# A change to a kernel

A Trainium2 kernel in raw Bass for eight cores. Each change is traced through the code before it is run; then its result is given, and at the end why.

## The inputs

From the reference program:

~~~python
kernel_name = 'mk_hybrid_d1_jaxref_1024_317c5b'
~~~

The reference program's inputs, by name, type and shape, before any split over the cores:

~~~text
L0_attn_a_x: float32 [8, 2048, 1024]
L0_attn_a_q_proj_weight: float32 [1024, 1024]
L0_attn_a_k_proj_weight: float32 [1024, 1024]
L0_attn_a_v_proj_weight: float32 [1024, 1024]
L0_attn_a_o_proj_weight: float32 [1024, 1024]
L0_attn_b_Wq: float32 [1024, 1024]
L0_attn_b_Wv: float32 [1024, 1024]
L0_attn_b_Wg: float32 [1024, 1024]
L0_attn_b_Wo: float32 [1024, 1024]
L0_attn_b_beta: float32 [16]
L0_attn_b_ln_gamma: float32 [1024]
L0_attn_b_ln_beta: float32 [1024]
L0_ffn_gw1: float32 [256, 1024]
L0_ffn_gb1: float32 [256]
L0_ffn_gw2: float32 [8, 256]
L0_ffn_gb2: float32 [8]
L0_ffn_qWm: float32 [1024, 1024]
L0_ffn_qU: float32 [8, 1024, 16]
L0_ffn_qS: float32 [8, 16]
L0_ffn_qV: float32 [8, 16, 1024]
L0_ffn_qb: float32 [1024]
L0_ffn_kWm: float32 [1024, 1024]
L0_ffn_kU: float32 [8, 1024, 16]
L0_ffn_kS: float32 [8, 16]
L0_ffn_kV: float32 [8, 16, 1024]
L0_ffn_kb: float32 [1024]
L0_ffn_vWm: float32 [1024, 1024]
L0_ffn_vU: float32 [8, 1024, 16]
L0_ffn_vS: float32 [8, 16]
L0_ffn_vV: float32 [8, 16, 1024]
L0_ffn_vb: float32 [1024]
L0_ffn_oWm: float32 [1024, 1024]
L0_ffn_oU: float32 [8, 1024, 16]
L0_ffn_oS: float32 [8, 16]
L0_ffn_oV: float32 [8, 16, 1024]
L0_ffn_ob: float32 [1024]
~~~

## The kernel

This version passes the check below. Parts that the changes do not touch are left out, as marked.

~~~python
import numpy as np
import ml_dtypes
import concourse.bass as bass
import concourse.mybir as mybir
from concourse.bass_utils import run_bass_kernel_spmd
F32 = mybir.dt.float32
BF16 = mybir.dt.bfloat16
AF = mybir.ActivationFunctionType
ALU = mybir.AluOpType
AX = mybir.AxisListType
D = 1024
T = 2048
ND = 8
NT = 16
NP = 8
DH = 64
CH = 512
EPS = 1e-5
ASCALE = float(DH) ** -0.5
NRING = 6
FFN = ("f1", "f2")
class Grp:
    def __init__(self, kind, L, args, n, w, by="v", source=None):
        self.kind, self.L, self.args = kind, L, args
        self.n, self.w, self.by, self.source = n, w, by, source
        self.done_k = None
        self.f = self.rel = self.bank = None
        self.before = None
class Cyc:
    def __init__(self, g, tk, last):
        self.g, self.tk, self.last = g, tk, last
        self.tiles = []
        self.pv = self.dn = None
class Att:
    def __init__(self, L, h, p, n):
        self.L, self.h, self.p = L, h, p
        self.n = n
        self.gi = None
class Plan:
    def __init__(self):
        self.steps = []
        self.at = {}
# ... lines 43 to 51 left out
        self.norms = []
    def step(self, *a):
        self.steps.append(a)
    def count(self, name, key=None, n=1):
        self.cnt[name] = self.cnt.get(name, 0) + n
        if key is not None:
            self.at[key] = self.cnt[name]
        return self.cnt[name]
    def delay(self, d, key, *a):
        self.later.append((self.tick + d, key, a))
    def flush(self, upto=None, key=None):
        keep = []
        for due, k, a in self.later:
            if (upto is not None and due <= upto) or (key is not None and k == key):
                self.special(a)
            else:
                keep.append((due, k, a))
        self.later = keep
    def special(self, a):
# ... lines 71 to 75 left out
        if a[0] == "ln2":
            L, t = a[1:]
            if L in ("a", "b"):
                self.count("pr", ("pr", L, t))
                self.step("pr", L, t)
            if t + 3 < NT:
                self.xl(L, t + 3)
    def advance(self):
        self.tick += 1
        self.flush(upto=self.tick)
    def begin(self, grp):
        bank = self.banks[self.turn % len(self.banks)]
        self.turn += 1
        grp.bank = bank
        grp.before = self.bank_user.get(bank)
        self.bank_user[bank] = grp
        self.nf += 1
        grp.f = self.nf
        self.at[("f", grp.kind, grp.L) + grp.args] = grp.f
    def atoms(self, grp, i0, i1):
        if i0 == 0:
            if grp.kind == "T":
                self.flush(key=("ln", grp.L, grp.args[0]))
            self.begin(grp)
        self.step("F", grp, i0, i1)
        if i1 == grp.n:
            if grp.by == "v":
                self.nv += 1
                grp.rel = self.nv
                self.at[("v", grp.kind, grp.L) + grp.args] = grp.rel
            else:
                self.na += 1
                grp.rel = self.na
                self.at[("a", grp.kind, grp.L) + grp.args] = grp.rel
            self.step("fe", grp)
            self.after(grp)
    def after(self, grp):
        L, k, a = grp.L, grp.kind, grp.args
        if k == "K":
            self.count("sq", ("sqk", L) + a)
# ... lines 116 to 122 left out
        elif k == "O" and a[1] == 1:
            t = a[0]
            self.step("xs", L, t)
            if L != "f2":
                self.norm(L, t)
            elif t + 3 < NT:
                self.xl(L, t + 3)
        elif k == "EV" and a[1] == 1:
# ... lines 131 to 134 left out
        elif k in ("EK", "EQ") and a[-1] == 1:
            self.raw_next(L, grp.rel)
    def raw_next(self, L, rel):
        if self.raws[L]:
            self.step("rl", L, self.raws[L].pop(0), "evicted", rel)
    def xl(self, L, t):
        if L in FFN:
            self.count("ob", ("ob", L, t))
        self.step("xl", L, t)
    def norm(self, L, t):
        self.count("ln1", ("ln1", L, t))
        self.step("ln1", L, t)
        self.delay(1, ("ln", L, t), "rs", L, t)
        self.delay(2, ("ln", L, t), "ln2", L, t)
    def dense(self, items):
        for it in items:
            if isinstance(it, Grp):
                self.atoms(it, 0, it.n)
                self.advance()
            else:
                self.do(it)
    def do(self, st):
        self.step(*st)
    def snap(self):
        return (self.nf, self.nv, self.na)
def build_plan():
    P = Plan()
    def o_items(L, tiles, by="v"):
        out = []
        for i, t in enumerate(tiles):
            if t == 0:
                out += [("xl", L, x) for x in range(3)]
            out.append(Grp("O", L, (t, 0), ND, 1.0))
            if L != "f2" and i > 1:
                out.append(Grp("T", L, (tiles[i - 2],), ND, 0.35, by))
            out.append(Grp("O", L, (t, 1), ND, 1.0))
        if L != "f2":
            out += [Grp("T", L, (x,), ND, 0.35, by) for x in tiles[-2:]]
        return out
    def f_pre(L):
        done = ("f", "Q", "a", 1, NP - 1, 1) if L == "f1" else ("f", "bg", "b", 3, 7)
        for key in ("Uv", "Uk", "Uq", ("V", 6), ("V", 7)):
            P.step("rl", L, key, "projected", done)
        P.step("vb", L, done)
    def kq_items(L, h, p, k_ch):
        out = []
        ek, eq = [], []
        if L in FFN:
            if k_ch and p + 1 < NP:
                ek = [Grp("EK", L, (p + 1, i), 4, 0.35) for i in range(2)]
# ... lines 185 to 193 left out
        nq = Grp("NQ", L, (h, p), 2, 1.0, source=qs[1])
        for g in nk + [nq]:
            P.at[("nid", g.kind, L) + g.args] = len(P.norms)
            P.norms.append(g)
        if len(ks) == 4:
            out += ks[:3] + [nk[0], ks[3]] + ek[:1] + [qs[0]] + ek[1:] + [nk[1], qs[1], nq] + eq
        elif len(ks) == 2:
            out += ks + [qs[0], nk[0], qs[1], nq]
        else:
            out += qs + [nq] + eq
        return out
    def do(st):
        if st[0] == "xl":
            P.xl(st[1], st[2])
        elif st[0] == "wl":
            P.count("wl" + st[2], st)
            P.step("wl", st)
        elif st[0] == "f_pre":
            f_pre(st[1])
        else:
            P.step(*st)
    P.do = do
    def needs(g):
        k, L, a = g.kind, g.L, g.args
        if k in ("K", "Q") and L in FFN:
            return [("E" + k, L) + ((a[0], 1) if k == "K" else (a[0], a[1], 1))]
        if k == "K" and a[1] >= 2 or k == "Q" and a[0] == 1:
            return [("T", "x", NT - 1)]
        if k == "EK":
            return [("K", L, a[0] - 1, 3)]
        if k == "EQ":
            return [("Q", L, 0, NP - 1, 1) if a[:2] == (1, 0) else ("Q", L, a[0], a[1] - 1, 1)]
        if k == "V":
            return [("T", "x", a[0])]
        if k == "T" and L != "x":
            return [("O", L, a[0] + 2, 0) if a[0] < 6 else ("O", L, 7, 1)]
        return []
    def attention(L, h, jobs):
        P.banks, P.turn = [7], 0
        P.step("att_on", P.nv, P.na)
        if h == 1:
            P.at[("base", L)] = P.nf
        causal = L == "a"
        cyc = []
        for p in range(NP):
            n = 8 * h + 8 if causal else NT
            g = Att(L, h, p, n)
            P.ng += 1
            g.gi = P.ng
            P.at[("att", L, h, p)] = g.gi
            for tk in range(n):
                c = Cyc(g, tk, tk == n - 1)
                for cl in range(2):
                    j = tk - 8 * h - 4 * cl
                    s = 128 * j if causal and j > 0 else 0
                    if s < CH:
                        P.nt += 1
                        c.tiles.append((cl, s, causal and j >= 0, P.nt))
                P.ncy += 1
                c.pv = P.ncy
                P.at[("cyc", P.nt)] = c
                for (_, _, _, ti) in c.tiles:
                    P.at[("tile", ti)] = c
                cyc.append(c)
        per = len(cyc) // NP
        queue, pre = [], []
        for items, by in jobs:
            for it in items:
                if isinstance(it, Grp):
                    late = 6 if it.kind in ("EK", "EQ") else 0
                    queue.append((it, min(by * per - 2 + late, len(cyc) - 1), (by - 1) * per, pre))
                    pre = []
                else:
                    pre.append(it)
        rest = pre
        wleft = [sum(it.w * it.n for it, b, _, _ in queue if b <= k) for k in range(len(cyc))]
        done_w = 0.0
        credit = 0.0
        cur, ai = None, 0
        def ready(e, k):
            it, early = e[0], e[2]
            if it.kind == "Q" and k < early:
                return False
            if it.source is not None:
                return it.source.done_k is not None and k >= it.source.done_k + 2
            return all(("f",) + key in P.at for key in needs(it))
        def run(e, k, a1):
            nonlocal cur, ai, done_w, credit
            it = e[0]
            if cur is None:
                for st in e[3]:
                    P.do(st)
                cur, ai = e, 0
            P.atoms(it, ai, a1)
            credit -= (a1 - ai) * it.w
            done_w += (a1 - ai) * it.w
            ai = a1
            if ai == it.n:
                it.done_k = k
                queue.remove(e)
                cur, ai = None, 0
        def first(k, small):
            for e in queue:
                if (e[0].n * e[0].w <= 3.0) == small:
                    if not ready(e, k):
                        return None
                    return e
            return None
        def fill(k, wide):
            e = cur
            if e is None and credit > (3.0 if wide else 6.0):
                e = first(k, False)
            if e is None and credit > 0:
                e = first(k, True)
            if e is not None:
                run(e, k, e[0].n)
        def overdue(k):
            while cur is not None or any(e[1] <= k for e in queue):
                e = cur or next(e for e in queue if e[1] <= k)
                run(e, k, e[0].n)
        pend = []
        def close(c):
            P.nd += 1
            for x in pend:
                x.dn = P.nd
            P.step("D", list(pend))
            pend.clear()
            if not c.last:
                return
            if h == 1 and L == "a" and c.g.p < 6:
                P.step("rl", "f1", ("V", c.g.p), "scored", c.pv)
            if h == 1 and L == "f1":
                P.step("bw", c.g.p, c.pv)
            P.flush(key="gn")
            P.step("ge", c.g, c)
            P.count("cx", ("cx", L, h, c.g.p))
            for i in range(10):
                P.delay(1 + i * min(c.g.n - 2, 10) // 10, "gn", "gn", c.g, i)
        def values(k):
            P.step("PV", cyc[k])
            pend.append(cyc[k])
        for k, c in enumerate(cyc):
            P.step("S", c)
            P.step("E", c)
            if any(m for _, _, m, _ in c.tiles):
                for (_, _, m, ti) in c.tiles:
                    if m:
                        P.count("mk", ("mk", ti))
                P.step("mk", c)
            rate = 0.0
            for k2 in range(k, len(cyc)):
                need = wleft[k2] - done_w
                if need > 0:
                    rate = max(rate, need / (k2 - k + 1))
            credit = min(credit, 10.0) + rate
            if k % 2:
                fill(k, True)
            elif k > 0:
                wide = rate > 4.5
                values(k - 2)
                if wide:
                    fill(k, True)
                values(k - 1)
                if not wide:
                    fill(k, False)
                close(cyc[k - 1])
                if wide:
                    fill(k, True)
            if any(e[1] <= k for e in queue):
                overdue(k)
            P.advance()
        values(len(cyc) - 2)
        values(len(cyc) - 1)
        close(cyc[-1])
        P.flush(key="gn")
        overdue(len(cyc))
        for st in rest:
            P.do(st)
    def second_half(L, k_ch):
        out = o_items(L, list(range(8)))
        at_ = [i for i, g in enumerate(out) if isinstance(g, Grp) and g.kind == "O" and g.args[1] == 0]
        jobs = [(kq_items(L, 1, 1, k_ch), 1)]
        if L == "a":
            out.insert(at_[NP - 2], ("f_pre", "f1"))
        for p in range(2, NP):
            jobs.append((out[at_[p - 2] if p > 2 else 0:at_[p - 1]] + kq_items(L, 1, p, k_ch), p))
        jobs.append((out[at_[NP - 2]:], NP))
        attention(L, 1, jobs)
    P.banks, P.turn = [7, 0, 1, 2, 3], 0
    do(("wl", "a", "K", 0, 0))
    do(("wl", "a", "Q", 0, 0))
    for t in range(3):
        P.xl("x", t)
    def do_x(st):
        if st[0] == "norm":
            P.norm("x", st[1])
        else:
            do(st)
    P.do = do_x
    kq = {(g.kind,) + g.args: g for g in kq_items("a", 0, 0, (0, 1)) if isinstance(g, Grp)}
    items = [("norm", 0), ("norm", 1)]
    for t in range(8):
# ... lines 396 to 404 left out
    P.flush(upto=P.tick + 5)
    late = {}
    for t in range(8, NT):
        x = [Grp("T", "x", (8,), ND, 0.35)] if t == 8 else []
        if t < NT - 2:
            x += [("norm", t + 2)]
        if t + 1 < NT:
            x.append(Grp("T", "x", (t + 1,), ND, 0.35))
        late[t] = x + [Grp("V", "a", (t, 0), ND, 1.0), Grp("V", "a", (t, 1), ND, 1.0)]
    jobs = []
    for p in range(2, NP):
        with_p = [8, 9] if p == 2 else [p + 7]
        x = kq_items("a", 0, p, (0, 1))
        for t in with_p:
            x = x[:4] + late[t] + x[4:] if t == with_p[-1] else late[t] + x
        jobs.append((x, p))
    jobs.append((late[NT - 1] + kq_items("a", 1, 0, (2, 3)), NP))
    attention("a", 0, jobs)
    P.flush(upto=P.tick + 5)
    do(("wl", "a", "O", 0, 0))
    second_half("a", (2, 3))
    P.flush(upto=P.tick + 5)
    def o_dense(L, tiles):
        its = o_items(L, tiles, "a")
        for g in its[:4]:
            P.atoms(g, 0, ND - 1)
        for g in its[:4]:
            P.atoms(g, ND - 1, ND)
            P.advance()
        P.dense(its[4:])
        P.flush(upto=P.tick + 5)
    def tail(L):
        P.banks, P.turn = [7, 0, 1, 2, 3], 0
        P.step("att_off", P.nt, P.nv)
        o_dense(L, list(range(8, NT)))
    def ffn(L):
        seq = [x for p in range(NP) for x in (("K", 0, p), ("Q", 0, p))] + [("Q", 1, 0), ("Q", 1, 1)]
        for p in range(1, NP):
            if p + 1 < NP:
                seq.append(("Q", 1, p + 1))
        P.raws[L] = seq
        if L == "f2":
            f_pre(L)
        P.step("f_load", L, P.ncy, P.nd)
# ... lines 449 to 465 left out
        items += [Grp("EQ", L, (0, 0, i), 4, 0.35) for i in range(2)]
        for m in range(NT):
            items += [Grp("V", L, (m, j), ND, 1.0) for j in range(2)]
        eo = [[Grp("EO", L, (blk, j), 1, 1.0) for j in range(2)] for blk in range(ND)]
        for it in kq_items(L, 0, 0, (0, 1, 2, 3)):
            items.append(it)
            if it.kind in ("K", "Q") and eo:
                items += eo.pop(0)
        for x in eo:
            items += x
        P.dense(items)
        P.flush(upto=P.tick + 5)
        jobs = []
        for p in range(1, NP):
            jobs.append((kq_items(L, 0, p, (0, 1, 2, 3)), p))
        jobs.append((kq_items(L, 1, 0, ()), NP))
        attention(L, 0, jobs)
        P.flush(upto=P.tick + 5)
        second_half(L, ())
        P.flush(upto=P.tick + 5)
    def b_layer():
# ... lines 487 to 489 left out
        P.banks, P.turn = [7, 0, 1, 2, 3, 4, 5, 6], 0
        def bap(c, d):
            P.count("ba", ("ba", c, d))
            P.step("bap", c, d)
        for c in range(4):
            o = {}
            if c >= 1:
                its = o_items("b", list(range(4 * c - 4, 4 * c)))
                n_o = [i for i, g in enumerate(its) if isinstance(g, Grp) and g.kind == "O" and g.args[1] == 0]
                o = {3: its[:n_o[1]], 4: its[n_o[1]:n_o[2]], 6: its[n_o[2]:n_o[3]], 7: its[n_o[3]:]}
            for d in range(ND):
# ... lines 501 to 506 left out
            if c == 3:
                for blk in range(6):
                    P.step("rl", "f2", ("V", blk), "projected", ("f", "bq", "b", 3, 7))
            P.dense([Grp("bs", "b", (c, 0), ND, 1.0), Grp("bs", "b", (c, 1), ND, 1.0)])
            P.step("bst", c)
# ... lines 512 to 521 left out
    def b_tail():
        o_dense("b", list(range(12, NT)))
# ... lines 524 to 528 left out
def _mk_consts():
    identb = np.eye(128, dtype=np.float32).astype(ml_dtypes.bfloat16)
    ones = np.ones((128, 128), dtype=ml_dtypes.bfloat16)
    p = np.arange(128)[:, None]
    f = np.arange(128)[None, :]
    tri = (f >= p).astype(np.float32)
    tri2 = np.concatenate([tri, tri], axis=1).astype(ml_dtypes.bfloat16)
    selp = np.zeros((128, 8), dtype=np.float32)
    for q in range(128):
        selp[q, q // 16] = 1.0
    return dict(IDENTB=identb, ONES=ones, TRI=tri2, SELP=selp)
ARENA = {"x": ("XB", None), "a": ("XA", "XB"), "f1": ("XB", "XA"),
         "b": ("XA", "XB"), "f2": ("XB", "XA")}
NEXT = {"x": "a", "a": "f1", "f1": "b", "b": "f2"}
SRC = {"x": "xin", "a": "xin", "f1": "Xs", "b": "Xs", "f2": "Xs"}
DST = {"a": "Xs", "f1": "Xs", "b": "Xs", "f2": "y"}
class Eng:
    def __init__(self, eng):
        self.e = eng
        self.seen = {}
    def wait_ge(self, sem, v):
        if v and v > self.seen.get(sem.name, 0):
            self.seen[sem.name] = v
            self.e.wait_ge(sem, v)
def build_program():
    nc = bass.Bass("TRN2", target_bir_lowering=False)
    P = build_plan()
    at = P.at
    dr = {}
    def din(name, shape, dtype=F32):
        dr[name] = nc.dram_tensor(name, shape, dtype, kind="ExternalInput")
# ... lines 560 to 583 left out
    dr["y"] = nc.dram_tensor("y", [T, D], F32, kind="ExternalOutput")
    dr["Xs"] = nc.dram_tensor("Xs", [T, D], F32, kind="Internal")
    def sb(name, shape, dt):
        return nc.alloc_sbuf_tensor(name, shape, dt)
    XA = sb("XA", [128, 16384], BF16)
    XB = sb("XB", [128, 16384], BF16)
    KT = sb("KT", [128, 16384], BF16)
    VT = sb("VT", [128, 16384], BF16)
    W1 = sb("W1", [128, 8192], BF16)
    ARE = {"XA": XA, "XB": XB}
    IDENTB = sb("IDENTBs", [128, 128], BF16)
    ONES = sb("ONESs", [128, 128], BF16)
    TRI = sb("TRIs", [128, 256], BF16)
    SELP = sb("SELPs", [128, 8], F32)
    CST = sb("CST", [128, 64], F32)
    FBQ, FBK = CST[:, 0:8], CST[:, 8:16]
    GB1, GB2 = CST[:, 16:18], CST[:, 18:26]
    FS = CST[:, 26:30]
    BETA, GAM, BET = CST[:, 30:38], CST[:, 38:46], CST[:, 46:54]
    EPSC = CST[:, 54:55]
    GW2 = sb("GW2s", [128, 16], F32)
    LAM = sb("LAM", [128, 8], F32)
    CAR = sb("CAR", [128, 8], F32)
    SM = sb("SM", [128, 96], F32)
    PWR = sb("PWR", [128, 2], F32)
    NEGC = sb("NEGC", [128, 16], F32)
    KMX = sb("KMX", [128, 32], F32)
    ONESF = sb("ONESF", [128, 1], F32)
    STT = [sb(f"STT{i}", [128, 12], F32) for i in range(2)]
    MV = [sb(f"MV{i}", [128, 2], F32) for i in range(2)]
    RSD = [sb(f"RSD{i}", [128, 2], F32) for i in range(2)]
    MISC = sb("MISC", [128, 29 * 1024], BF16)
    mo = [0]
    def misc(n):
        a = MISC[:, mo[0]:mo[0] + n]
        mo[0] += n
        return a
    RING = [misc(1024) for _ in range(NRING)]
    QT = [misc(1024) for _ in range(2)]
    KS = misc(1024)
    QS = misc(1024)
    RAWB = [misc(2048) for _ in range(2)]
    RAW = [a.bitcast(F32) for a in RAWB]
    LVT = {x: misc(1024) for x in "kqv"}
    LU = {x: misc(1024) for x in "kqv"}
    LVT["o"], LU["o"] = LVT["v"], LU["v"]
    SQ = misc(2048)
    DN = misc(1024).bitcast(F32)
    PVF = [misc(1024).bitcast(F32) for _ in range(2)]
    RB = [misc(1024).bitcast(F32) for _ in range(2)]
    OB = misc(2048).bitcast(F32)
# ... lines 635 to 637 left out
    ACC = {"a": MISC[:, 17408:19456].bitcast(F32), "b": MISC[:, 20480:22528].bitcast(F32)}
    YB = [[MISC[:, i * 4096 + d * 512:i * 4096 + (d + 1) * 512] for d in range(ND)]
          for i in range(2)]
    YQ = [MISC[:, 8192 + d * 512:8192 + (d + 1) * 512] for d in range(ND)]
    ST = [MISC[:, 12288 + i * 1024:12288 + (i + 1) * 1024].bitcast(F32) for i in range(2)]
    BM = [MISC[:, 14336 + i * 1024:14336 + (i + 1) * 1024].bitcast(F32) for i in range(4)]
    Z1 = [MISC[:, 18432 + i * 1024:18432 + (i + 1) * 1024].bitcast(F32) for i in range(2)] + PVF
    GT = [[VT[:, 8192 + i * 4096 + d * 512:8192 + i * 4096 + (d + 1) * 512]
           for d in range(ND)] for i in range(2)]
    BW = {"bv": KT[:, 0:8192], "bq": KT[:, 8192:16384], "bg": VT[:, 0:8192]}
    PSD = [nc.alloc_psum_tensor(f"psd{i}", [128, 1024], F32) for i in range(2)]
    PSX = [nc.alloc_psum_tensor(f"psx{i}", [128, 512], F32) for i in range(4)]
    BK = [PSD[0][:, 0:512], PSD[0][:, 512:1024], PSD[1][:, 0:512], PSD[1][:, 512:1024],
          PSX[0][:], PSX[1][:], PSX[2][:], PSX[3][:]]
    PVB = [BK[4], BK[5]]
    DENB = BK[6]
    def xcol(name, dt, t0, n):
        o = (t0 // 1024) * 8192 + dt * 1024 + t0 % 1024
        return ARE[name][:, o:o + n]
    def xt(L, dt, t0, n):
        return xcol(ARENA[L][0], dt, t0, n)
    def ctx(L, dt, t0, n):
        return xcol(ARENA[L][1], dt, t0, n)
    def scratch(L, t):
        if L == "x":
            return XB, 8192
        if L == "b" and t < 8:
            return XB, 8192
        return ARE[ARENA[L][0]], 0
    def xo(L, t):
        a, base = scratch(L, t)
        base += (t % 3) * 2048
        return a[:, base:base + 2048].bitcast(F32)
    def xn(L, t):
        a, base = scratch(L, t)
        base += 6144 + (t % 2) * 1024
        return a[:, base:base + 1024]
# ... lines 675 to 678 left out
    vFE, vGE, vCX, vLN, vXN, vPR, vGT, vBS, vBA, vSF = (
        sem("v_grp"), sem("v_pvout"), sem("v_ctx"), sem("v_stat"), sem("v_xn"), sem("v_pool"),
        sem("v_gate"), sem("v_bst"), sem("v_bap"), sem("v_self"))
# ... lines 682 to 686 left out
           "Q": [sem("d_wq0"), sem("d_wq1")]}
# ... lines 688 to 699 left out
    NCO = 16 * len(consts)
    dv = {}
    n = {"xl": [0] * 3, "xs": [0] * 3}
    for st in P.steps:
# ... lines 704 to 719 left out
    for st in P.steps:
# ... lines 721 to 731 left out
    def rawplace(L, s_):
        if s_ < 2:
            return RAW[s_]
        if s_ < 5:
            o = 8192 + (s_ - 2) * 2048
            return ARE[ARENA[L][1]][:, o:o + 2048].bitcast(F32)
        return KT[:, (s_ - 5) * 2048:(s_ - 4) * 2048].bitcast(F32)
    def raw(key):
        return rawplace(key[0], rawslot[key])
    def vbias(L):
        return ARE[ARENA[L][1]][:, 8192 + 3 * 2048:16384].bitcast(F32)
    NGV, NGA = 16, 3
    def gate_v(L, n_):
        return (at[("gate", L)] - 1) * NGV + n_
    with nc.Block("main") as blk:
        @blk.tensor
        def _(t_):
# ... lines 749 to 751 left out
            def operands(g):
                L, a, k = g.L, g.args, g.kind
                if g.before is not None:
                    if g.before.by == "v":
                        t.wait_ge(vFE, g.before.rel)
                    else:
                        t.wait_ge(aGE, g.before.rel)
                if k in ("V", "K", "Q", "bv", "bq", "bg"):
                    prev = {"a": "x", "f1": "a", "b": "f1", "f2": "b"}[L]
                    hi = {"V": lambda: a[0], "K": lambda: 4 * a[1] + 3,
                          "Q": lambda: 8 * a[0] + 4 * a[2] + 3}.get(k, lambda: 4 * a[0] + 3)()
# ... lines 763 to 774 left out
                elif k in ("K", "Q"):
                    if L in FFN:
                        e = "E" + k
                        key = ("v", e, L, a[0], 1) if k == "K" else ("v", e, L, a[0], a[1], 1)
# ... lines 779 to 811 left out
            def atom(g, i):
                L, a, k, o = g.L, g.args, g.kind, BK[g.bank]
                st, sp = i == 0, i == g.n - 1
                if k == "V":
# ... lines 816 to 818 left out
                if k == "K":
                    p, ch = a
                    w = KS if L in FFN else KS2[(at[("wl", L, "K", ch // 2, p)] - 1) % 2]
                    return mm(o, w[:, i * 128:(i + 1) * 128], xt(L, i, ch * CH, CH), start=st, stop=sp)
                if k == "Q":
                    h, p, cl = a
                    w = QS if L in FFN else QS2[(at[("wl", L, "Q", h, p)] - 1) % 2]
                    return mm(o, w[:, i * 128:(i + 1) * 128],
                              xt(L, i, h * 1024 + cl * CH, CH), start=st, stop=sp)
                if k in ("NK", "NQ"):
                    b = (at[("nid", k, L) + a] % 2) * 1024 + i * CH
                    return mm(o, ONES[:], SQ[:, b:b + CH], start=st, stop=sp)
                if k == "EV" or k == "EO":
                    b, j = a
                    x = "v" if k == "EV" else "o"
                    return mm(o, LVT[x][:, b * 128:(b + 1) * 128], LU[x][:, j * 512:(j + 1) * 512],
                              start=st, stop=sp)
                if k == "EK" or k == "EQ":
                    x = "k" if k == "EK" else "q"
                    p = a[0] if k == "EK" else a[1]
                    b = 4 * a[-1] + i
                    return mm(o[:, i * 128:(i + 1) * 128], LVT[x][:, b * 128:(b + 1) * 128],
                              LU[x][:, p * 128:(p + 1) * 128], start=True, stop=True)
                if k == "O":
                    tt, j = a
# ... lines 844 to 857 left out
            for st in P.steps:
                if st[0] == "F":
# ... lines 860 to 862 left out
                    for i in range(st[2], st[3]):
                        if g.kind in ("bv", "bq", "bg") and g.args[0] == 0 and i == 0:
                            if g.kind == "bg":
                                t.wait_ge(dBG, 16 * ND)
                            else:
                                t.wait_ge(dBW[g.args[1]], 32)
                        if g.kind == "O" and g.L == "b":
                            t.wait_ge(vBA, at[("ba", g.args[0] // 4, i)])
                        elif g.kind == "O" and i == ND - 1:
                            t.wait_ge(vCX, at[("cx", g.L, g.args[0] // 8, NP - 1)])
                        ins = atom(g, i)
                    if st[3] == g.n:
                        ins.then_inc(sFL, 1)
                elif st[0] == "att_on":
                    t.wait_ge(vFE, st[1])
                    t.wait_ge(aGE, st[2])
                elif st[0] == "att_off":
                    t.wait_ge(aEX, st[1])
                    t.wait_ge(vFE, st[2])
                elif st[0] == "b_begin":
                    t.wait_ge(vCX, at[("cx", "f1", 1, NP - 1)])
                elif st[0] == "S":
                    c = st[1]
                    g = c.g
                    L, h, p = g.L, g.h, g.p
                    t.wait_ge(vFE, at[("v", "Q", L, h, p, 1)])
                    t.wait_ge(vFE, at[("v", "K", L, p, c.tk // 4)])
                    ks = KT[:, p * 2048 + c.tk * 128:p * 2048 + (c.tk + 1) * 128]
                    q = QT[g.gi % 2]
                    for (cl, s, _, ti) in c.tiles:
                        if ti > 2:
                            t.wait_ge(aEX, ti - 2)
                        pd = PSD[(ti - 1) % 2]
                        mm(pd[:, s:CH], ks[0:64, :], q[0:64, cl * CH + s:(cl + 1) * CH],
                           start=True, stop=True, tile_position=(0, 0))
                        mm(pd[:, CH + s:2 * CH], ks[64:128, :], q[64:128, cl * CH + s:(cl + 1) * CH],
                           start=True, stop=True, tile_position=(64, 0)).then_inc(sSC, 1)
                elif st[0] == "PV":
                    c = st[1]
                    g = c.g
                    if c.tk == 0:
                        t.wait_ge(vGE, g.gi - 1)
                        t.wait_ge(vFE, max(at[("v", "V", g.L, m, j)]
                                           for m in range(g.n) for j in range(2)))
                    va = VT[:, c.tk * 1024 + g.p * 128:c.tk * 1024 + (g.p + 1) * 128]
                    for (cl, s, msk, ti) in c.tiles:
                        t.wait_ge(aEX, ti)
                        if msk:
                            t.wait_ge(gMK, at[("mk", ti)])
                        r = RING[(ti - 1) % NRING]
                        lastk = c.tk == g.n - 1 - (4 if (g.L == "a" and cl == 0) else 0)
                        mm(PVB[cl][0:64, s:CH], va[:, 0:64], r[:, s:CH],
                           start=(c.tk == 0), stop=lastk, tile_position=(0, 0))
                        ins = mm(PVB[cl][64:128, s:CH], va[:, 64:128], r[:, CH + s:2 * CH],
                                 start=(c.tk == 0), stop=lastk, tile_position=(0, 64))
                    ins.then_inc(sPV, 1)
                elif st[0] == "D":
                    for c in st[1]:
                        g = c.g
                        for (cl, s, _, ti) in c.tiles:
                            r = RING[(ti - 1) % NRING]
                            lastk = c.tk == g.n - 1 - (4 if (g.L == "a" and cl == 0) else 0)
                            for hd in range(2):
                                q0 = 64 * cl + 32 * hd
                                ins = mm(DENB[q0:q0 + 32, s:CH], ONES[:, 0:32],
                                         r[:, hd * CH + s:(hd + 1) * CH],
                                         start=(c.tk == 0), stop=lastk, tile_position=(0, q0))
                    ins.then_inc(sDN, 1)
                elif st[0] == "gate":
                    L = st[1]
                    src = "a" if L == "f1" else "b"
                    t.wait_ge(dGL, 32 * at[("gl", L)])
                    t.wait_ge(vFE, st[2])
                    t.wait_ge(aGE, st[3])
                    t.wait_ge(vGE, st[4])
                    t.wait_ge(vSF, 2)
                    t.wait_ge(gPR, at[("pr", src, NT - 1)])
                    for dt in range(ND):
                        ins = mm(BK[4][:, 16 + dt:17 + dt], ACC[src][:, dt * 128:(dt + 1) * 128], ONESF[:],
                                 start=True, stop=True)
                    ins.then_inc(sGA, 1)
                    t.wait_ge(vGT, gates[0] * NGV + 1)
                    for i in range(2):
                        for dt in range(ND):
                            ins = mm(BK[4][:, i:i + 1], GW1[:, dt * 256 + i * 128:dt * 256 + (i + 1) * 128],
                                     SM[:, dt:dt + 1], start=(dt == 0), stop=(dt == ND - 1))
                    ins.then_inc(sGA, 1)
                    t.wait_ge(aGT, gates[0] * NGA + 2)
                    for i in range(2):
                        ins = mm(BK[5][:, 0:8], SM[:, 8 + i:9 + i].broadcast_to([128, 128]),
                                 GW2[:, i * 8:(i + 1) * 8], start=(i == 0), stop=(i == 1))
                    ins.then_inc(sGA, 1)
                    gates[0] += 1
        @blk.scalar
        def _(s_):
            s = Eng(s_)
            gates = [0]
            nself = [0]
            s_.dma_start(IDENTB[:], dr["IDENTB"][:]).then_inc(dID, 16)
# ... lines 962 to 964 left out
            for st in P.steps:
                if st[0] == "E":
# ... lines 967 to 969 left out
                    sc = ASCALE if g.L == "a" else 1.0
                    col = (g.gi - 1) % 16
                    for (cl, q0, _, ti) in c.tiles:
                        s.wait_ge(sSC, ti)
                        if ti > NRING:
                            o = at[("tile", ti - NRING)]
                            s.wait_ge(sPV, o.pv)
                            s.wait_ge(sDN, o.dn)
                        pd = PSD[(ti - 1) % 2][:].rearrange("p (a n) -> p a n", a=2)[:, :, q0:CH]
                        r = RING[(ti - 1) % NRING].rearrange("p (a n) -> p a n", a=2)[:, :, q0:CH]
                        s_.activation(r, pd, AF.Exp, bias=NEGC[:, col:col + 1],
                                      scale=sc).then_inc(aEX, 1)
                elif st[0] == "fe" and st[1].by == "a":
                    g = st[1]
                    L, a = g.L, g.args
                    s.wait_ge(sFL, g.f)
                    if g.kind == "T":
                        nx = NEXT[L]
                        src = BK[g.bank].bitcast(BF16).rearrange("p (a n) -> p a n", a=ND)
# ... lines 989 to 991 left out
                        s_.copy(dst, src).then_inc(aGE, 1)
                    elif g.kind == "bg":
                        c, d = a
                        if c >= 2:
# ... lines 996 to 1020 left out
                elif st[0] == "gate":
                    L = st[1]
# ... lines 1023 to 1030 left out
        def _(v_):
# ... lines 1032 to 1036 left out
            def chain(ins):
                nself[0] += 1
                ins.then_inc(vSF, 1)
            def join():
                v.wait_ge(vSF, nself[0])
            chain(v_.memset(EPSC, EPS))
            chain(v_.memset(ONESF[:], 1.0))
            for st in P.steps:
                if st[0] == "att_on":
                    v.wait_ge(dCO, NCO)
                if st[0] == "fe" and st[1].by == "v":
                    g = st[1]
                    L, a, k, o = g.L, g.args, g.kind, BK[g.bank]
                    v.wait_ge(sFL, g.f)
                    if k == "V":
                        m, j = a
                        dst = VT[:, m * 1024 + j * 512:m * 1024 + (j + 1) * 512]
                        if L in FFN:
                            v.wait_ge(dGL, 32 * at[("gl", L)])
                            ins = v_.tensor_add(dst, o, vbias(L)[:, j * 512:(j + 1) * 512])
                        else:
                            ins = v_.tensor_copy(dst, o)
                    elif k == "K":
                        p, ch = a
                        dst = KT[:, p * 2048 + ch * CH:p * 2048 + (ch + 1) * CH]
                        if L in FFN:
                            ins = v_.tensor_scalar(dst, o, FBK[:, p:p + 1], None, ALU.add)
                        else:
                            ins = v_.tensor_copy(dst, o)
                    elif k == "Q":
                        h, p, cl = a
                        dst = QT[at[("att", L, h, p)] % 2][:, cl * CH:(cl + 1) * CH]
                        if L in FFN:
                            ins = v_.tensor_scalar(dst, o, FBQ[:, p:p + 1], ASCALE, ALU.add, ALU.mult)
                        else:
                            ins = v_.tensor_copy(dst, o)
                    elif k == "NK":
# ... lines 1074 to 1076 left out
                        else:
                            chain(v_.reduce_max(KMX[:, 13:14], o, AX.X))
                            join()
                            ins = v_.tensor_tensor(KMX[:, p:p + 1], KMX[:, p:p + 1], KMX[:, 13:14],
                                                   ALU.max)
                    elif k == "NQ":
                        h, p = a
# ... lines 1084 to 1099 left out
                    elif k == "O":
                        tt, j = a
                        if L in FFN:
                            v.wait_ge(gOB, at[("ob", L, tt)])
                        v.wait_ge(dXL[tt % 3], dv[("xl", L, tt)])
# ... lines 1105 to 1116 left out
                            init = 0.0
                        else:
                            v.wait_ge(vSF, car_at[d])
                            init = CAR[:, d:d + 1]
                        ins = v_.tensor_tensor_scan(ST[d % 2], LAM[:, d:d + 1].broadcast_to([128, CH]),
                                                    o, init, ALU.mult, ALU.add)
                    elif k == "bq":
                        c, d = a
                        v.wait_ge(vFE, at[("v", "bv", "b", c, d)])
                        if c >= 2:
                            v.wait_ge(sFL, at[("f", "bs", "b", c - 2, 0)])
                        chain(v_.tensor_copy(CAR[:, d:d + 1], ST[d % 2][:, CH - 1:CH]))
                        car_at[d] = nself[0]
                        ins = v_.tensor_tensor(YB[c % 2][d], o, ST[d % 2], ALU.mult)
                    elif k == "bs":
                        c, w = a
                        dst = BM[0] if w == 0 else BM[1]
                        ins = v_.tensor_scalar(dst, o, 1.0 / D, None, ALU.mult)
                    ins.then_inc(vFE, 1)
                elif st[0] == "ge":
                    g, c = st[1], st[2]
                    v.wait_ge(vCX, at[("cx", g.L, g.h, g.p)] - 1)
                    v.wait_ge(sPV, c.pv)
                    v.wait_ge(sDN, c.dn)
                    v_.tensor_copy(PVF[0], PVB[0])
                    v_.tensor_copy(PVF[1], PVB[1])
                    v_.tensor_copy(DN, DENB).then_inc(vGE, 1)
                elif st[0] == "gn":
                    g, i = st[1], st[2]
                    if i < 4:
                        v.wait_ge(vGE, g.gi)
                        d = DN[:, i * 128:(i + 1) * 128]
                        chain(v_.reciprocal(d, d))
                        gn_at[i] = nself[0]
                    elif i < 8:
                        v.wait_ge(vSF, gn_at[3])
                        cl = (i - 4) // 2
                        for q in range(2 * (i % 2), 2 * (i % 2) + 2):
                            q0 = 64 * cl + 32 * (q // 2)
                            ins = v_.tensor_copy(RB[cl][32 * q:32 * q + 32, :], DN[q0:q0 + 32, :])
                        chain(ins)
                        gn_at[i] = nself[0]
                    else:
                        cl = i - 8
                        v.wait_ge(vSF, gn_at[5 + 2 * cl])
                        if g.L in FFN and g.h == 0 and g.p == 0:
                            for tt in (13, 14, 15):
                                v.wait_ge(dXS[tt % 3], dv[("xs", "a" if g.L == "f1" else "b", tt)])
                        ins = v_.tensor_mul(ctx(g.L, g.p, g.h * 1024 + cl * CH, CH), PVF[cl], RB[cl])
                        if cl == 1:
                            ins.then_inc(vCX, 1)
                elif st[0] == "ln1":
                    _, L, tt = st
                    if L == "x":
                        v.wait_ge(dXL[tt % 3], dv[("xl", L, tt)])
# ... lines 1172 to 1219 left out
                elif st[0] == "gate":
                    L = st[1]
                    base = gates[0] * NGV
                    nv_ = [base]
                    def gi_(ins):
                        nv_[0] += 1
                        ins.then_inc(vGT, 1)
                    def gj():
                        v.wait_ge(vGT, nv_[0])
# ... lines 1229 to 1232 left out
                    gj()
                    gi_(v_.max(SM[:, 24:32], SM[:, 16:24]))
                    gj()
                    gi_(v_.tensor_scalar(SM[:, 31:32], SM[:, 24:25], -1.0, None, ALU.mult))
# ... lines 1237 to 1256 left out
                elif st[0] == "o_load" and st[1] in FFN:
                    L = st[1]
# ... lines 1259 to 1263 left out
        def _(g_):
# ... lines 1265 to 1269 left out
            for st in P.steps:
# ... lines 1271 to 1313 left out
                if st[0] == "wl":
# ... lines 1315 to 1322 left out
                    elif x == "O":
                        g.wait_ge(sFL, at[("f", "V", "a", NT - 1, 1)])
                        g_.dma_start(W1[:].rearrange("q (i j) -> q i j", i=ND),
                                     dr["aWo"][:].rearrange("(i q) j -> q i j", q=128)
# ... lines 1327 to 1338 left out
                elif st[0] == "sq":
# ... lines 1340 to 1350 left out
                    if nid >= 2:
                        g.wait_ge(sFL, P.norms[nid - 2].f)
                    o = (nid % 2) * 1024 + i * CH
                    g_.tensor_mul(SQ[:, o:o + CH], src, src).then_inc(gSQ, 1)
                elif st[0] == "mk":
                    g.wait_ge(dCO, NCO)
                    for (cl, s0, m, ti) in st[1].tiles:
                        if m:
                            g.wait_ge(aEX, ti)
                            r = RING[(ti - 1) % NRING].rearrange("p (a n) -> p a n", a=2)[:, :, s0:s0 + 128]
                            g_.tensor_mul(r, r, TRI[:].rearrange("p (a n) -> p a n", a=2)
# ... lines 1362 to 1367 left out
                elif st[0] == "f_load":
                    L = st[1]
# ... lines 1370 to 1373 left out
                elif st[0] == "o_load" and st[1] in FFN:
                    L = st[1]
                    g.wait_ge(sFL, at[("f", "EV", L, ND - 1, 1)])
                    g_.dma_start(LVT["o"], dr["fVTo"][:]).then_inc(dOL, 16)
                elif st[0] == "o_load":
                    g.wait_ge(sFL, at[("f", "O", "f1", NT - 1, 1)])
                    g_.dma_start(W1[:].rearrange("q (i j) -> q i j", i=ND),
                                 dr["bWo"][:].rearrange("(i q) j -> q i j", q=128)
# ... lines 1382 to 1396 left out
        def _(p_):
            p = Eng(p_)
            for st in P.steps:
# ... lines 1400 to 1423 left out
                elif st[0] == "f_load":
                    L = st[1]
# ... lines 1426 to 1459 left out
def host_inputs(inp):
    c = np.ascontiguousarray
    def a(name):
        return np.asarray(inp[name], dtype=np.float32)
    def slices(w):
        return c(w.reshape(8, 128, 8, 128).transpose(0, 3, 2, 1).reshape(8, 128, 1024))
# ... lines 1466 to 1483 left out
    d["fbv"] = c(np.tile(a("L0_ffn_vb").reshape(1, D), (128, 1)))
    d["fbo"] = c(np.tile(a("L0_ffn_ob").reshape(1, D), (128, 1)))
# ... lines 1486 to 1488 left out
    d["gb2"] = c(np.tile(a("L0_ffn_gb2").reshape(1, 8), (128, 1)))
# ... lines 1490 to 1493 left out
def kernel(**inp):
    shared = host_inputs(inp)
    x = np.asarray(inp["L0_attn_a_x"])
    nc = build_program()
    in_maps = []
    for b in range(8):
        m = dict(shared)
        m["xin"] = np.ascontiguousarray(x[b])
        in_maps.append(m)
    res = run_bass_kernel_spmd(nc, in_maps, core_ids=list(range(8)))
    out = np.stack([np.asarray(r["y"]) for r in res.results], axis=0)
    return np.ascontiguousarray(out.astype(np.float32))
~~~

## The check

Each version is built for the chip and then run in the instruction-level simulator with its race detector on. The run must end, and the outputs must be finite and agree with the reference within bounds. A version can fail by a data race, a semaphore race, a deadlock, NaN or inf, wrong values, a read of memory that it has not written, or a refusal by the build. The simulator fills memory that was never written with NaN and refuses most reads of bytes that still belong to an earlier tile. The race detector takes semaphore waits and drains, with what follows from them, as order. Queue order serves between TensorE's matmuls and transposes, except in the row-tile case below; on another engine it does not order a compute instruction's write after an earlier compute instruction's read, whatever the distance. It also counts as data races, when nothing orders them, two engines on one PSUM bank and 32-partition quadrant, reads included; two matmuls from different row tiles of one tiling mode into one bank and quadrant; and two Pool instructions in which different Q7 cores both read or both write the same 16 partitions, the cores being counted from each operand's start partition. A wait on an engine's compute instruction covers its earlier compute instructions. Most reads of SBUF or PSUM bytes last written under another tensor's name are refused, padding included.

## Change 1, to the kernel above

~~~diff
--- before.py
+++ after.py
@@ -299,14 +299,22 @@
                         return None
                     return e
             return None
-        def fill(k, wide):
+        def fill(k, rate):
+            nonlocal credit
             e = cur
-            if e is None and credit > (3.0 if wide else 6.0):
+            if e is None and credit > 1.5:
                 e = first(k, False)
             if e is None and credit > 0:
                 e = first(k, True)
-            if e is not None:
-                run(e, k, e[0].n)
+            if e is None and credit > 0:
+                e = first(k, False)
+            if e is None:
+                return
+            it = e[0]
+            i = ai if cur is not None else 0
+            left = it.n - i
+            want = max(1, round(credit / it.w))
+            run(e, k, it.n if rate > 4.5 or left <= want + 1 else i + max(2, want))
         def overdue(k):
             while cur is not None or any(e[1] <= k for e in queue):
                 e = cur or next(e for e in queue if e[1] <= k)
@@ -329,11 +337,7 @@
             P.count("cx", ("cx", L, h, c.g.p))
             for i in range(10):
                 P.delay(1 + i * min(c.g.n - 2, 10) // 10, "gn", "gn", c.g, i)
-        def values(k):
-            P.step("PV", cyc[k])
-            pend.append(cyc[k])
         for k, c in enumerate(cyc):
-            P.step("S", c)
             P.step("E", c)
             if any(m for _, _, m, _ in c.tiles):
                 for (_, _, m, ti) in c.tiles:
@@ -345,25 +349,21 @@
                 need = wleft[k2] - done_w
                 if need > 0:
                     rate = max(rate, need / (k2 - k + 1))
-            credit = min(credit, 10.0) + rate
-            if k % 2:
-                fill(k, True)
-            elif k > 0:
-                wide = rate > 4.5
-                values(k - 2)
-                if wide:
-                    fill(k, True)
-                values(k - 1)
-                if not wide:
-                    fill(k, False)
-                close(cyc[k - 1])
-                if wide:
-                    fill(k, True)
+            credit = min(credit, 6.0) + rate
+            P.step("S", c, 0)
+            fill(k, rate)
             if any(e[1] <= k for e in queue):
                 overdue(k)
+            if len(c.tiles) == 2:
+                P.step("S", c, 1)
+            if k > 0:
+                P.step("PV", cyc[k - 1])
+                pend.append(cyc[k - 1])
+                if len(pend) == 2:
+                    close(cyc[k - 1])
             P.advance()
-        values(len(cyc) - 2)
-        values(len(cyc) - 1)
+        P.step("PV", cyc[-1])
+        pend.append(cyc[-1])
         close(cyc[-1])
         P.flush(key="gn")
         overdue(len(cyc))
@@ -889,7 +889,7 @@
                     t.wait_ge(vFE, at[("v", "K", L, p, c.tk // 4)])
                     ks = KT[:, p * 2048 + c.tk * 128:p * 2048 + (c.tk + 1) * 128]
                     q = QT[g.gi % 2]
-                    for (cl, s, _, ti) in c.tiles:
+                    for (cl, s, _, ti) in c.tiles[st[2]:st[2] + 1]:
                         if ti > 2:
                             t.wait_ge(aEX, ti - 2)
                         pd = PSD[(ti - 1) % 2]
@@ -901,11 +901,12 @@
                     c = st[1]
                     g = c.g
                     if c.tk == 0:
-                        t.wait_ge(vGE, g.gi - 1)
                         t.wait_ge(vFE, max(at[("v", "V", g.L, m, j)]
                                            for m in range(g.n) for j in range(2)))
                     va = VT[:, c.tk * 1024 + g.p * 128:c.tk * 1024 + (g.p + 1) * 128]
                     for (cl, s, msk, ti) in c.tiles:
+                        if c.tk == 0 and g.gi > 1:
+                            t.wait_ge(vGE, 3 * (g.gi - 1) - 2 + cl)
                         t.wait_ge(aEX, ti)
                         if msk:
                             t.wait_ge(gMK, at[("mk", ti)])
@@ -917,6 +918,8 @@
                                  start=(c.tk == 0), stop=lastk, tile_position=(0, 64))
                     ins.then_inc(sPV, 1)
                 elif st[0] == "D":
+                    if st[1][0].tk == 0 and st[1][0].g.gi > 1:
+                        t.wait_ge(vGE, 3 * (st[1][0].g.gi - 1))
                     for c in st[1]:
                         g = c.g
                         for (cl, s, _, ti) in c.tiles:
@@ -934,7 +937,7 @@
                     t.wait_ge(dGL, 32 * at[("gl", L)])
                     t.wait_ge(vFE, st[2])
                     t.wait_ge(aGE, st[3])
-                    t.wait_ge(vGE, st[4])
+                    t.wait_ge(vGE, 3 * st[4])
                     t.wait_ge(vSF, 2)
                     t.wait_ge(gPR, at[("pr", src, NT - 1)])
                     for dt in range(ND):
@@ -1138,13 +1141,13 @@
                     v.wait_ge(vCX, at[("cx", g.L, g.h, g.p)] - 1)
                     v.wait_ge(sPV, c.pv)
                     v.wait_ge(sDN, c.dn)
-                    v_.tensor_copy(PVF[0], PVB[0])
-                    v_.tensor_copy(PVF[1], PVB[1])
+                    v_.tensor_copy(PVF[0], PVB[0]).then_inc(vGE, 1)
+                    v_.tensor_copy(PVF[1], PVB[1]).then_inc(vGE, 1)
                     v_.tensor_copy(DN, DENB).then_inc(vGE, 1)
                 elif st[0] == "gn":
                     g, i = st[1], st[2]
                     if i < 4:
-                        v.wait_ge(vGE, g.gi)
+                        v.wait_ge(vGE, 3 * g.gi)
                         d = DN[:, i * 128:(i + 1) * 128]
                         chain(v_.reciprocal(d, d))
                         gn_at[i] = nself[0]
~~~

### Trace

1. Hunks, in order.
 - `fill(k, rate)`: new credit thresholds, and a group may be run in part (bank 7).
 - `values` is removed, and `P.step("S", c)` leaves its place before E.
 - Main loop: credit cap 6; order E, mk, S tile 0, fill, overdue, S tile 1, PV(k-1), and D when two are pending; the tail is rewritten.
 - PE S: one tile per step, by slice `c.tiles[st[2]:st[2] + 1]`.
 - PE PV: the vGE wait moves into the tile loop, with values 3*(gi-1)-2+cl.
 - PE D: a new wait on vGE for 3*(gi-1).
 - PE gate: `3 * st[4]`.
 - DVE ge: three increments of vGE instead of one; gn waits for `3 * g.gi`.

2. Partial runs. With n=8, w=1.0 and credit 2.6, want is 3, left is 8, so atoms 0..2 run and `cur` is kept. The next trip resumes at ai=3. At left=3 with want=1, a1 is i+2, below n; at left ≤ want+1 the group is finished, so a1 never passes n. `atoms` calls `begin` only at i0==0 and emits "fe" only at i1==n. sFL is incremented under `if st[3] == g.n`. Does another group enter bank 7 in between? `fill` and `overdue` both take `cur` first, so none does. The lines that call `operands` under "F" are left out; the kernel's `o_dense` already splits a group at ND-1, so the step form is not new. `fill` declares `nonlocal credit`, and its reads of `cur` and `ai` are plain closure reads.

3. Matmuls interleaved with a part-done group. S writes PSD (banks 0 to 3), PV banks 4 and 5, D bank 6; the group owns bank 7. By the PSUM page of the Trainium skill a first matmul clears bits only in its own bank and written quadrants, so the partial sum in bank 7 survives.

4. S and sSC. A two-tile cycle issues tile 0, then tile 1, each with its own `.then_inc(sSC, 1)`; a one-tile cycle issues tile 0 only, guarded by `len(c.tiles) == 2`. The count still equals ti in order. `t.wait_ge(aEX, ti - 2)` protects PSD[(ti-1)%2]. Tile 3 waits for exp 1, tile 4 for exp 2.

5. PV and D order. At k=1: PV(0), pend=[0]. At k=2: PV(1), D for [0,1]. At k=4: D for [2,3]. Lengths are 64 or 128, so the last k is odd and leaves pend=[len-2]; the tail adds PV(len-1) and closes both. Group lengths 8 and 16 are even, so a `last` cycle is always the second of its pair, and `close` sees it. The tk==0 cycle is always the first of its pair, so `st[1][0].tk == 0` catches every group start.

6. Ring of six. Does E(k) wait for a release that PE issues only after S(k)? Tile ti-6 lies in cycle k-3 or earlier. PV(k-3) is at step k-2, and its D at step k-2 or k-1. Both precede S(k,0) on PE. Closed, one-tile cycles included, since those reach further back.

7. The new vGE scale. For gi=2: PV cl 0 waits for 1 (copy of PVB[0] done), cl 1 for 2, D for 3. Bank 4 is written while DVE still reads bank 5 or 6, which are different banks. At tk=0 both tiles exist: j ≤ 0 gives s=0. Increments come from DVE alone, in FIFO order, so each value has one meaning. gn reads DN after 3*gi, which includes the DN copy. The next ge overwrites PVF and DN after `v.wait_ge(vCX, ... - 1)`, which follows the previous group's i=9 multiply. Any vGE user in a left-out line cannot be checked.

8. Deadlock through Pool. PE now has the fill between S(k,0) and S(k,1), while mk(k) stands earlier in Pool order and waits on aEX. If a fill needed a later Pool step (sq, wl) and mk(k) needed S(k,1), there would be a cycle. Masks need causal and j≥0. For relative tk 0..3 that is cl 0, tiles[0]; for 4..7 only cl 1 remains, which is again tiles[0]. So mk(k) needs only S(k,0), already issued before the fill. No cycle there, even where overdue runs NQ without the ready test.

9. Deadlock through ScalarE. E(k) holds both exps, and the second needs S(k,1), after the fill. Would a fill at k need ScalarE work placed after E(k)? Groups inside `attention` use by="v", so their evictions are on DVE. A T group flushes "rs" and "ln2"; the engine of "rs" is left out, so ScalarE is taken as the hard case. "rs" is due one tick after `norm`, so it precedes E(k+1) unless T runs in the same step as its own O(t,1). `fill` runs at most one group per step, so only `overdue` could do that.
 - Layer a: deadlines fall at relative tk=6 or 14, which are one-tile cycles; E(k) then needs only S(k,0).
 - f1, second half: T(t-2) follows O(t,0), two tiles later, for all but the end. At the end O(7,1), T(6), T(7) are due at k=126. The last job is 43.2 of weight over 16 cycles, about 2.7 a step, and rate is recomputed as the remainder over the steps left. The final steps are T groups of 2.8 each, so O(7,1) should finish by about 124 or 125 and its "rs" stands before E(126). The pacing is not bounded to the last atom here, so a small risk stays.

10. DVE order. fe at step k stands before ge at step k; ge waits for PV(k-1) and D, which need E(k-1) only. The next fill waits for fe(k), already ahead of ge. This closes without a loop.

11. Q buffers. A Q for group p starts no earlier than k=(p-1)*per, after every S of group p-2. Its eviction waits on sFL of a PE group later than those S, so QT[gi%2] is free. Raw loads marked "scored" wait for c.pv; that PV still follows every S of its group.

12. Weighing. No unordered access or unmet wait was found on the printed lines. The riskiest new access is next-group PV into bank 4 while ge still copies the others, closed by `t.wait_ge(vGE, 3 * (g.gi - 1) - 2 + cl)` and the separate `.then_inc(vGE, 1)`. The remaining doubt is a cycle PE–ScalarE at the end of f1, and unseen vGE users. The forecast is that this version passes.

Verdict before the run: it passes the check (chance of passing: 82 in 100).

### Result

The version deadlocked.

~~~text
DeadlockException: Deadlock detected!
simulate(): machine quiescent with 5 timeline(s) still parked — deadlock:
  Core 0: PE waits for PL, PL waits for PE.
  Core 0: PE is stuck at I-812 (EventSemaphore, just before kernel.py:915): g_mask (Sem119) is 20 and must be >= 21. PL I-24199 (TensorTensor, kernel.py:1364) would add 1, but comes 3 instructions after I-24196, where PL is stuck; 107 more instructions would add to it.
  Core 0: PL is stuck at I-24196 (EventSemaphore, just before kernel.py:1357): t_grp (Sem103) is 58 and must be >= 60. PE I-825 (Matmult, kernel.py:817) would add 1, but comes 13 instructions after I-812, where PE is stuck; 781 more instructions would add to it.
  Core 0: SP is stuck at I-25661 (EventSemaphore, just before kernel.py:1420): v_xn (Sem113) is 12 and must be >= 13. DVE I-20510 (TensorScalarPtr, kernel.py:1191) would add 1, but comes 1 instruction after I-20509, where DVE is stuck; 51 more instructions would add to it.
  Core 0: ACT is stuck at I-16288 (EventSemaphore, just before kernel.py:983): t_score (Sem100) is 34 and must be >= 35. PE I-816 (Matmult, kernel.py:898) would add 1, but comes 4 instructions after I-812, where PE is stuck; 1309 more instructions would add to it.
  Core 0: DVE is stuck at I-20509 (EventSemaphore, just before kernel.py:1191): g_rstd (Sem166) is 12 and must be >= 13. PL I-24203 (TensorTensor, kernel.py:1281) would add 1, but comes 7 instructions after I-24196, where PL is stuck; 51 more instructions would add to it.
~~~

## Trying a fix

PE, in PV, waits for g_mask 21. Pool's mask at 1364 stands behind an `sq` waiting for t_grp 60, with 58 reached. Groups 59 and 60 follow that PV on PE. The `sq` waits for `P.norms[nid - 2].f`, the last reader of its half of SQ. `credit > 1.5` lets `fill` keep choosing large groups, so a K or Q overtakes the NK or NQ two norms back; here likely K of pair 4 passes NK of pair 3. Pool then waits for a later PE group, with a mask between. A repair can hold each K or Q that `fill` would choose until that norm is planned; `ready` does so and keeps the new pacing. O(t,1) can likewise pass T(t-2), whose two-deep `xn` buffer the LN of t likely rewrites; `needs` must order them.

~~~diff
--- before.py
+++ after.py
@@ -196,4 +196,8 @@
             P.at[("nid", g.kind, L) + g.args] = len(P.norms)
             P.norms.append(g)
+        for i, g in enumerate(ks):
+            g.own = nk[i // 2]
+        for g in qs:
+            g.own = nq
         if len(ks) == 4:
             out += ks[:3] + [nk[0], ks[3]] + ek[:1] + [qs[0]] + ek[1:] + [nk[1], qs[1], nq] + eq
@@ -228,4 +232,6 @@
         if k == "T" and L != "x":
             return [("O", L, a[0] + 2, 0) if a[0] < 6 else ("O", L, 7, 1)]
+        if k == "O" and L != "f2" and a[1] == 1 and a[0] > 1:
+            return [("T", L, a[0] - 2)]
         return []
     def attention(L, h, jobs):
@@ -273,4 +279,8 @@
         def ready(e, k):
             it, early = e[0], e[2]
+            if it.kind in ("K", "Q"):
+                nid = P.norms.index(it.own)
+                if nid >= 2 and P.norms[nid - 2].f is None:
+                    return False
             if it.kind == "Q" and k < early:
                 return False
~~~

Inside `attention`, each `sq` now waits for a PE group planned before its own K or Q, so Pool reaches the mask. A blocked large group leaves `fill` to the small ones, and `overdue` keeps queue order, in which the norm and T come first. O(t,1) needs T(t-2), which needs only O(t,0), so no circle arises. Risks: the pairing of `ks` with `nk` rests on left-out lines, and a vGE user or another overtaken wait may be hidden there. Chance of passing: 77 in 100.

The patched version passed the check.

The run shows that the three hunks together cure the deadlock. The reported wait is the one that the hold on K and Q addresses, but that hold was not run alone. The patched version was not run on a chip. The patch gives up part of the freedom of large groups to overtake small ones. The O hunk rests on left-out lines of `ln2` and no run tested it alone, so its need is not proven. The pairing of `ks` with `nk` was also inferred.

## Why change 1 failed

Each engine meets its waits in program order, so PE must not wait for work that stands behind another engine's wait before PE has issued the group that ends that wait. Before the change `ready` did not ask for this order either; the pacing happened to keep it. A chip would hang too; the Trainium skill's page on hangs lists unsatisfiable semaphore waits.

The trace in hindsight. Step 8 went wrong. It tested only whether "a fill needed a later Pool step (sq, wl) and mk(k) needed S(k,1)", and ended "No cycle there". It treated `sq` as something PE waits for; it did not ask what `sq` itself waits for, nor look at the mask of a later cycle behind it. Step 10 is wrong where it says that PV(k-1) and D "need E(k-1) only": PV of a masked tile also waits for Pool, by `t.wait_ge(gMK, at[("mk", ti)])`, and this is the wait at which PE stopped.

Step 1 recorded the "new credit thresholds", but no step followed the reordering they allow, although `first` chooses large and small groups separately. Step 12 repeats the error: it reports no unmet wait on the printed lines, though `g.wait_ge(sFL, P.norms[nid - 2].f)` is printed, and its "remaining doubt" leaves this cycle out.

Step 9 put its doubt between PE and ScalarE at the end of f1. The message shows ACT and DVE parked downstream instead, and g_rstd raised by Pool, so the hard case that step assumed for "rs" is not the one at hand. The order of T(t-2) and O(t,1) under the new thresholds deserved the same question as the norms.

To carry over. When a change lets a planner issue groups in another order, list every wait that a queued group's follow-up step makes on another group. Then check that readiness, or another rule of the plan, issues that group before its engine waits for any later work on the waiting engine (here the masks).
